# A change to a kernel

A Trainium2 kernel in raw Bass. Each change is traced through the code before it is run; then its result is given, and at the end why.

## The inputs

From the reference program:

~~~python
kernel_name = 'mk_macaron_d1_jaxref_r8_ca2da3'
_drawn_inputs = setup_inputs
def setup_inputs(seed: int=0):
    np.random.seed(seed)
    _w = jnp.asarray
    def _L0_attn_setup():
        import jax, jax.numpy as jnp
        import numpy as np
        HEADS = 16
        def _split_heads(t, h):
            b, y, hd = t.shape
            d = hd // h
            return t.reshape(b, y, h, d).transpose(0, 2, 1, 3).reshape(b * h, y, d)
        def _merge_heads(t, b, h):
            bh, y, d = t.shape
            return t.reshape(b, h, y, d).transpose(0, 2, 1, 3).reshape(b, y, h * d)
        key = jax.random.key(seed)
        ks = jax.random.split(key, 5)
        B, S, D = (8, 512, 128)
        scale = 1.0 / np.sqrt(D)
        x = jax.random.normal(ks[0], (B, S, D), dtype=jnp.float32)
        Wq = jax.random.normal(ks[1], (D, D), dtype=jnp.float32) * scale
        Wk = jax.random.normal(ks[2], (D, D), dtype=jnp.float32) * scale
        Wv = jax.random.normal(ks[3], (D, D), dtype=jnp.float32) * scale
        Wo = jax.random.normal(ks[4], (D, D), dtype=jnp.float32) * scale
        return {'x': x, 'Wq': Wq, 'Wk': Wk, 'Wv': Wv, 'Wo': Wo}
    _L0_attn_in = _L0_attn_setup()
    def _L0_ffn_setup():
        import jax, jax.numpy as jnp
        import numpy as np
        B, S, DIM = (4, 256, 128)
        E, K, HID = (8, 2, 512)
        key = jax.random.key(seed)
        ks = jax.random.split(key, 8)
        init = lambda k, sh: jax.random.normal(k, sh, jnp.float32) * 0.02
        return {'x': jax.random.normal(ks[0], (B, S, DIM), jnp.float32), 'gate_w': init(ks[1], (DIM, E)), 'gate_b': jnp.zeros((E,), jnp.float32), 'w1': init(ks[2], (E, DIM, HID)), 'b1': jnp.zeros((E, HID), jnp.float32), 'w2': init(ks[3], (E, HID, DIM)), 'b2': jnp.zeros((E, DIM), jnp.float32), 'ws1': init(ks[4], (DIM, HID)), 'bs1': jnp.zeros((HID,), jnp.float32), 'ws2': init(ks[5], (HID, DIM)), 'bs2': jnp.zeros((DIM,), jnp.float32)}
    _L0_ffn_in = _L0_ffn_setup()
    _d = {'L0_attn_x': _L0_attn_in['x'], 'L0_attn_Wq': _L0_attn_in['Wq'], 'L0_attn_Wk': _L0_attn_in['Wk'], 'L0_attn_Wv': _L0_attn_in['Wv'], 'L0_attn_Wo': _L0_attn_in['Wo'], 'L0_ffn_gate_w': _L0_ffn_in['gate_w'], 'L0_ffn_gate_b': _L0_ffn_in['gate_b'], 'L0_ffn_w1': _L0_ffn_in['w1'], 'L0_ffn_b1': _L0_ffn_in['b1'], 'L0_ffn_w2': _L0_ffn_in['w2'], 'L0_ffn_b2': _L0_ffn_in['b2'], 'L0_ffn_ws1': _L0_ffn_in['ws1'], 'L0_ffn_bs1': _L0_ffn_in['bs1'], 'L0_ffn_ws2': _L0_ffn_in['ws2'], 'L0_ffn_bs2': _L0_ffn_in['bs2']}
    _x0 = _d['L0_attn_x']
    _d['L0_attn_x'] = jax.random.normal(jax.random.fold_in(jax.random.key(seed), 1), (32, 256, 128), dtype=_x0.dtype)
    del _x0
    return _d
def setup_inputs(seed=0):
    import zlib
    import numpy as np
    out = dict(_drawn_inputs(seed))
    spreads = {'L0_ffn_gate_b': (0.0, 0.1),
     'L0_ffn_b1': (0.0, 0.416),
     'L0_ffn_b2': (0.0, 0.1),
     'L0_ffn_bs1': (0.0, 0.317),
     'L0_ffn_bs2': (0.0, 0.1)}
    factors = {}
    for name, (base, spread) in spreads.items():
        noise = np.random.default_rng([zlib.crc32(name.encode()), seed]).standard_normal(out[name].shape)
        drawn = base * np.exp(spread * noise) if base else spread * noise
        out[name] = jnp.asarray(drawn.astype(out[name].dtype))
    for name, factor in factors.items():
        out[name] = (out[name] * factor).astype(out[name].dtype)
    return out
~~~

## The kernel

This version passes the check below. Parts that the changes do not touch are left out, as marked.

~~~python
from contextlib import ExitStack
import numpy as np
import concourse.bass as bass
from concourse import mybir
F32 = mybir.dt.float32
BF16 = mybir.dt.bfloat16
I32 = mybir.dt.int32
ALU = mybir.AluOpType
ACT = mybir.ActivationFunctionType
AX = mybir.AxisListType
P = 128
HEAD = 8
EPS = 1e-5
ROOT_SEED = 0x5F3759DF
ROOT_ROUNDS = 3
BIG = 3.0e38
TILES = 8
HALF = TILES // 2
SEQS = TILES // 2
CHUNK = TILES * P
BT = 4
BLOCK = BT * P
UNIT = P
PAIR = 2 * UNIT
PAIRS = BLOCK // PAIR
UNITS = BLOCK // UNIT
RING = 4
STAGED = 4
AHEAD = 5
PER_GROUP = 4
GROUPS = ((0, 0, 2), (0, 2, 2), (1, 0, 4), (2, 0, 4), (3, 0, 2), (3, 2, 2))
ORDER = (("S", 0, 0, 8), ("R", 0), ("R", 1), ("R", 2), ("S", 1, 0, 8), ("S", 2, 0, 4), ("R", 3), ("R", 4),
         ("R", 5), ("S", 2, 4, 8), ("S", 3, 0, 8))
START = ((-12, -8, -4, 0), (8, 15, 22, 29), (50, 62, 74, 86), (98, 110, 122, 134), (163, 168, 176, 184), (191, 196, 201, 208))
FIRST_FFN = dict(stats1=-4, norm1=0, turn1=1, split=1, low=1, gate=1, route=2, gate_tanh=2, rank=3, take_ranks=3, slots=4, weights=4,
                 count=5, table=5, share=2)
SECOND_ROUTE = dict(stats1=0, norm1=1, turn1=3, split=3, gate=4, low=5, route=6, gate_tanh=6, rank=7, take_ranks=8, slots=8,
                    weights=9, count=9, table=10, share=6)
MIDDLE = dict(combine0=0, combine1=1, stats0=2, norm0=3, gram=5, ga=6, scores=7, soft1=8, head_tanh=8, turn0a=8, soft2=9, turn0b=9,
              ct=10, weff=11, out=12, att_add=13, stats1=13, norm1=14, turn1=15, split=15, gate=16, low=16, route=17, gate_tanh=18,
              rank=19, take_ranks=20, slots=20, weights=20, count=20, table=20, share=17)
LAST = dict(combine0=0, combine1=1)
PLANS = (FIRST_FFN, SECOND_ROUTE, MIDDLE, MIDDLE, LAST, LAST)
EXPERT_AT = (-12, -7, -5, -3, -1, 2, 4, 6, 8)
BIAS_AT = -10
STORE_AT = ((178, 186, 202, 204), (206, 210, 214, 220))
SENDS = (("f", 0, 0), ("f", 0, 1), ("f", 0, 2), ("f", 0, 3), ("f", 1, 0), ("f", 1, 1), ("f", 1, 2),
         ("f", 1, 3), ("g", 2, 0), ("g", 2, 1), ("g", 2, 2), ("f", 2, 0), ("g", 2, 3), ("f", 2, 1),
         ("f", 2, 2), ("g", 3, 0), ("f", 2, 3), ("g", 3, 1), ("g", 3, 2), ("f", 3, 0), ("g", 3, 3),
         ("f", 3, 1), ("f", 3, 2), ("f", 3, 3), ("g", 4, 0), ("g", 4, 1), ("g", 4, 2), ("g", 4, 3),
         ("g", 5, 0), ("g", 5, 1), ("g", 5, 2), ("g", 5, 3))
def macaron_block(nc, x, wq, wk, wv, wo, gate_w, gate_b, w1, b1, w2, b2, ws1, bs1, ws2, bs2, out):
    batch, seq, dim = x.shape
    experts, _, hidden = w1.shape
    HC = hidden // P
    NX = experts + 1
    SH = experts
    tokens = batch * seq
    chunks = tokens // CHUNK
    assert dim == P and seq == 2 * P and HC == 4 and chunks == 2 * PER_GROUP
    K2 = 2 * TILES
    HALF_SCALE = float(0.5 / np.sqrt(HEAD))
    group_tokens = [count * CHUNK for _, _, count in GROUPS]
    CAP = [t + UNIT for t in group_tokens]
    RT = [(2 * t - experts) // UNIT + experts for t in group_tokens]
    NB = [-(-r // UNITS) for r in RT]
    ODD_BLOCKS = experts // UNITS
    NP = [b * PAIRS for b in NB]
    LONE = ODD_BLOCKS * UNITS
    ALONE = [(b - ODD_BLOCKS) * PAIRS for b in NB]
    base, first_entry, rows = [], [], 0
    for j in range(len(GROUPS)):
        base.append(rows)
        first_entry.append(sum(ALONE[:j]) + j * LONE)
        rows += experts * CAP[j] + PAIR
    SHARED_ROWS = rows
    XROWS = SHARED_ROWS + 4 * PER_GROUP * CHUNK
    NU = sum(ALONE) + len(GROUPS) * LONE
    NPM = max(NP)
    RTM = NPM + LONE
    BLOCKS = []
    for what in ORDER:
        if what[0] == "S":
            BLOCKS += [("S", what[1], i) for i in range(what[2], what[3])]
        else:
            BLOCKS += [("R", what[1], i) for i in range(NB[what[1]])]
    TOTAL = len(BLOCKS)
    FIRST_STEP = min(min(START[0]) + PLANS[0]["stats1"], -2 * AHEAD) // 2
    LAST_STEP = max(TOTAL, max(STORE_AT[1]) // 2 + 1)
    with ExitStack() as ctx:
        def sb(name, shape, dt=F32):
            return ctx.enter_context(nc.sbuf_tensor(name, shape, dt))
        def sem(name):
            return ctx.enter_context(nc.semaphore(name))
        def psum(name, shape, dt=F32):
            return ctx.enter_context(nc.psum_tensor(name, shape, dt))
        xbuf = nc.dram_tensor("slots_in", [XROWS, 2 * P], BF16, kind="Internal").ap()
        ybuf = [nc.dram_tensor(f"slots_out{j}", [NB[j] * BLOCK, P], F32, kind="Internal").ap() for j in range(len(GROUPS))]
        X = sb("X", [P, chunks * TILES, P])
        w1h = sb("w1h", [P, NX, hidden], BF16)
        w1l = sb("w1l", [P, NX, hidden], BF16)
        w2h = sb("w2h", [P, NX, HC * P], BF16)
        w2l = sb("w2l", [P, NX, HC * P], BF16)
        b1row = sb("b1row", [NX * HC, P])
        b1t = sb("b1t", [P, NX * HC])
        b2x = sb("b2x", [3 * 32, P])
        b2m = sb("b2m", [3 * 32, P])
        b2p = sb("b2p", [3 * 32, 3, P], BF16)
        b2rep = sb("b2rep", [3 * 32, BT, P], BF16)
        sel = sb("sel", [3 * 32, NX, P], BF16)
        wst = sb("wst", [P, STAGED, 2, hidden])
        watt = sb("watt", [P, 4, P])
        wqT = sb("wqT", [P, P])
        wkT = sb("wkT", [P, P])
        woT = sb("woT", [P, P])
        gw = sb("gw", [P, experts])
        gb = sb("gb", [P, experts])
        idf = sb("idf", [P, P])
        onesb = sb("onesb", [P, P], BF16)
        upper = sb("upper", [P, P], BF16)
        mask = sb("mask", [P, P])
        rev = sb("rev", [P, experts])
        ecap = {cap: sb(f"ecap{cap}", [P, experts]) for cap in sorted(set(CAP))}
        tri = sb("tri", [P, experts, experts])
        nidx = sb("nidx", [1, NPM])
        lidx = sb("lidx", [1, LONE])
        second = sb("second", [1, LONE // 2, 2])
        zero = sb("zero", [P, 2, 2 * P], BF16)
        xT = sb("xT", [P, RING, 2, BLOCK], BF16)
        g32 = sb("g32", [P, 2, HC, BLOCK])
# ... lines 131 to 183 left out
        padf = sb("padf", [1, experts])
        padrow = sb("padrow", [1, len(GROUPS), experts], I32)
        cnt_i = sb("cnt_i", [P, experts], I32)
        nb_i = sb("nb_i", [P, 2, experts], I32)
# ... lines 188 to 205 left out
        c0 = psum("c0", [P, HALF, P])
# ... lines 207 to 222 left out
        xn_turned, xnT_ready = sem("xn_turned"), sem("xnT_ready")
# ... lines 224 to 228 left out
        sums_ready, count_done, count_taken = sem("sums_ready"), sem("count_done"), sem("count_taken")
# ... lines 230 to 238 left out
        def feed(L, s):
            return L * PER_GROUP + s
        def pass_no(L, s):
            return (L - 2) * PER_GROUP + s
        def chunk_of(L, s):
            return s + (L % 2) * PER_GROUP
        def group_of(L, s):
            return [j for j, (l, a, count) in enumerate(GROUPS) if l == L and a <= s < a + count][0]
        def closes_group(L, s):
            l, a, count = GROUPS[group_of(L, s)]
            return s == a + count - 1
        def norm_no(L, s, which):
            if L < 2:
                return feed(L, s)
            return 2 * PER_GROUP + 2 * pass_no(L, s) + which
        def due(h):
            found = []
            for L in range(len(PLANS)):
                for s in range(PER_GROUP):
                    names = [name for name, at in PLANS[L].items() if START[L][s] + at == h]
                    if names:
                        found.append((L, s, names))
            return found
        def routed(n):
            return BLOCKS[n][0] == "R"
        def routed_until(n):
            return sum(1 for m in range(n) if routed(m))
        def shared_until(n):
            return n - routed_until(n)
        def opens_group(n):
            return n < TOTAL and routed(n) and BLOCKS[n][2] == 0
        def entries(n):
            _, j, i = BLOCKS[n]
            pure = NB[j] - ODD_BLOCKS
            if i < pure:
                return [first_entry[j] + i * PAIRS + h for h in range(PAIRS)]
            return [first_entry[j] + ALONE[j] + (i - pure) * UNITS + h for h in range(UNITS)]
        def landed(n):
            return sum(16 * (len(entries(m)) if routed(m) else 1) for m in range(n % RING, n + 1, RING))
        def stores_until(r, slot):
            return 16 * len(range(slot, r, RING))
        def wait_apart(eng, sem, value):
            eng.wait_ge(sem, value)
            eng.sem_inc(passed, 1)
        def top_half(values):
            return values.bitcast(BF16).rearrange("p (n h) -> p n h", h=2)[:, :, 1]
        def top_halves(values):
            return values.bitcast(BF16).rearrange("p j (n h) -> p j n h", h=2)[:, :, :, 1]
        def by_tile(rows):
            return rows.rearrange("(t p) d -> p t d", p=P)
        def look_up(eng, table, n, most):
            return nc.values_load(table[0:1, bass.ds(n, 1)], engines=[eng.engine], min_val=0, max_val=most,
                                  skip_runtime_bounds_check_because="the table is built from counts that bound its values")
        def sent(eng, L, s):
            f = feed(L, s)
            eng.wait_ge(scattered[f % 2], 16 * K2 * (f // 2 + 1))
        def shared_kept(eng, L, s):
            f = feed(L, s)
            eng.wait_ge(shared_stored[f % 2], 16 * (f // 2 + 1))
        def rows_free(eng, L, s):
            f = feed(L, s)
            if f >= 2:
                sent(eng, (f - 2) // PER_GROUP, (f - 2) % PER_GROUP)
                shared_kept(eng, (f - 2) // PER_GROUP, (f - 2) % PER_GROUP)
        block = ctx.enter_context(nc.Block())
        @block.sync
        def _(sp):
            def load_x(c):
                sp.dma_start(X[:, c * TILES:(c + 1) * TILES, :].rearrange("p (b j) d -> p b j d", b=SEQS),
                             x_v[c]).then_inc(xload[min(c, PER_GROUP)], 16)
            def load_expert(n):
                e = SH if n == 0 else n - 1
                if n >= STAGED:
                    sp.wait_ge(w_lo, 2 * (n - STAGED + 1))
                sp.dma_start(wst[:, n % STAGED, 0, :], ws1 if e == SH else w1[e]).then_inc(wload[n % STAGED], 16)
                sp.dma_start(wst[:, n % STAGED, 1, :].rearrange("p (j d) -> p j d", j=HC),
                             (ws2 if e == SH else w2[e]).rearrange("(j p) d -> p j d", p=P)).then_inc(wload[n % STAGED], 16)
            def store_shared(L, s):
                f = feed(L, s)
                wait_apart(sp, split_lo, f + 1)
                row = SHARED_ROWS + f * CHUNK
                sp.dma_start(by_tile(xbuf[row:row + CHUNK, :]), xhl[:, f % 2, :, :]).then_inc(shared_stored[f % 2], 16)
            def load_block(n):
                slot = n % RING
                kind, a, i = BLOCKS[n]
                if n >= RING:
                    wait_apart(sp, up_done, HC * (n - RING + 1))
                if kind == "S":
                    assert (a, i // 2) in shared_out
                    shared_kept(sp, a, i // 2)
                    row = SHARED_ROWS + a * PER_GROUP * CHUNK + i * BLOCK
                    sp.dma_start_transpose(xT[:, slot, :, :], xbuf[row:row + BLOCK, :]).then_inc(block_in[slot], 16)
                else:
                    if i == 0:
                        pad_slots(a)
                        l, s0, count = GROUPS[a]
                        for s in range(max(s0, s0 + count - 2), s0 + count):
                            sent(sp, l, s)
                    own = entries(n)
                    span = BLOCK // len(own)
                    for h, at in enumerate(own):
                        row = look_up(sp, rtab, at, XROWS - PAIR)
                        sp.dma_start_transpose(xT[:, slot, :, h * span:(h + 1) * span], xbuf[bass.ds(row, span), :])\
                            .then_inc(block_in[slot], 16)
            def store_block(n):
                r = routed_until(n)
                _, j, i = BLOCKS[n]
                wait_apart(sp, y_ready, r + 1)
                sp.dma_start(by_tile(ybuf[j][i * BLOCK:(i + 1) * BLOCK, :]), yout[:, r % RING, :, :])\
                    .then_inc(y_stored[r % RING], 16)
            def pad_slots(j):
                sp.wait_ge(table_ready, j + 1)
                for e in range(experts):
                    row = look_up(sp, padrow[:, j, :], e, XROWS - PAIR)
                    sp.dma_start(xbuf[bass.ds(row, UNIT), :], zero[:, 0, :])\
                        .then_inc(padded, 16)
                sp.wait_ge(padded, 16 * experts * (j + 1))
            def store_chunk(L, s):
                c = chunk_of(L, s)
                wait_apart(sp, combined, pass_no(L, s) + 1)
                last_add = max(n for n in range(TOTAL) if BLOCKS[n] == ("S", L - 2, 2 * s + 1))
                sp.wait_ge(y_added, shared_until(last_add + 1))
                for b in range(SEQS):
                    src = X[:, bass.ds(c * TILES + 2 * b, 2), :]
                    dst = out[bass.ds(c * SEQS + b, 1)].rearrange("a (p j) d -> (a p) j d", j=2)
                    sp.dma_start(dst, src).then_inc(stored, 16)
            load_x(0)
            sp.dma_start(gw[:, :], gate_w).then_inc(gload, 16)
            sp.dma_start(gb[:, :], gate_b.rearrange("(a e) -> a e", a=1).to_broadcast([P, experts])).then_inc(gload, 16)
            load_x(1)
            load_expert(0)
            sp.wait_ge(b2_zeroed, 1)
            for r in range(0, 3 * 32, 32):
                sp.dma_start(b2x[r:r + experts, :], b2).then_inc(b2_loaded, 16)
                sp.dma_start(b2x[r + experts:r + NX, :], bs2.rearrange("(a d) -> a d", a=1)).then_inc(b2_loaded, 16)
            sp.dma_start(b1row[0:experts * HC, :], b1.rearrange("e (j p) -> (e j) p", p=P)).then_inc(aload, 16)
            sp.dma_start(b1row[experts * HC:NX * HC, :], bs1.rearrange("(j p) -> j p", p=P)).then_inc(aload, 16)
            for n, w in enumerate((wq, wk, wv, wo)):
                sp.dma_start(watt[:, n, :], w).then_inc(aload, 16)
            load_x(2)
            for n in range(1, STAGED):
                load_expert(n)
            shared_out = set()
            def parts(h):
                for L, s, at in due(h):
                    if "share" in at:
                        store_shared(L, s)
                        shared_out.add((L, s))
                        if (L, s) == (0, 0):
                            for c in range(3, chunks):
                                load_x(c)
                            sp.wait_ge(const_ready, 3)
                            for j in range(len(GROUPS)):
                                row = base[j] + experts * CAP[j]
                                sp.dma_start(xbuf[row:row + PAIR, :].rearrange("(p j) d -> p j d", j=2), zero[:, :, :])\
                                    .then_inc(zero_ready, 16)
                for L in (4, 5):
                    for s in range(PER_GROUP):
                        if STORE_AT[L - 4][s] == h:
                            store_chunk(L, s)
                for n in range(STAGED, NX):
                    if EXPERT_AT[n - STAGED] + 1 == h:
                        load_expert(n)
            for n in range(FIRST_STEP, LAST_STEP):
                parts(2 * n)
                if 0 <= n < TOTAL and routed(n) and opens_group(n + AHEAD):
                    store_block(n)
                if 0 <= n + AHEAD < TOTAL:
                    if opens_group(n + AHEAD) and BLOCKS[n + AHEAD][1] == 0:
                        sp.wait_ge(zero_ready, 16 * len(GROUPS))
                    load_block(n + AHEAD)
                if 0 <= n < TOTAL and routed(n) and not opens_group(n + AHEAD):
                    store_block(n)
                parts(2 * n + 1)
            sp.wait_ge(stored, 16 * SEQS * chunks)
            for t in range(RING):
                sp.wait_ge(y_stored[t], stores_until(routed_until(TOTAL), t))
                sp.wait_ge(block_in[t], landed(TOTAL - RING + (t - TOTAL) % RING))
        @block.gpsimd
        def _(pool):
            order = [0]
            def put(inst):
                order[0] += 1
                inst.then_inc(pool_order, 1)
            def settle():
                pool.wait_ge(pool_order, order[0])
            put(pool.memset(idf[:, :], 0.0))
            settle()
            pool.affine_select(out=idf[:, :], in_=idf[:, :], compare_op=ALU.not_equal, fill=1.0, base=0,
                               pattern=[[-1, P]], channel_multiplier=1).then_inc(const_ready, 1)
            put(pool.memset(upper[:, :], 0.0))
            put(pool.iota(rev[:, :], [[-1, experts]], base=experts, channel_multiplier=0, allow_small_or_imprecise_dtypes=True))
            for cap in ecap:
                put(pool.iota(ecap[cap][:, :], [[cap, experts]], base=0, channel_multiplier=0, allow_small_or_imprecise_dtypes=True))
            put(pool.memset(asum[:, :], 0.0))
            put(pool.memset(onesb[:, :], 1.0))
            settle()
            put(pool.affine_select(out=upper[:, :], in_=upper[:, :], compare_op=ALU.is_ge, fill=1.0, base=0,
                                   pattern=[[-1, P]], channel_multiplier=1))
            settle()
            pool.memset(zero[:, :, :], 0.0).then_inc(const_ready, 1)
            put(pool.memset(mask[:, :], 1.0))
            put(pool.memset(tri[:, :, :], 1.0))
            put(pool.memset(sel[:, :, :], 0.0))
            put(pool.iota(nidx[:, :], [[1, NPM]], base=0, channel_multiplier=0, allow_small_or_imprecise_dtypes=True))
            put(pool.iota(lidx[:, :], [[-1, LONE]], base=LONE - 1, channel_multiplier=0, allow_small_or_imprecise_dtypes=True))
            put(pool.iota(second[:, :, :], [[0, LONE // 2], [UNIT, 2]], base=0, channel_multiplier=0,
                          allow_small_or_imprecise_dtypes=True))
            settle()
            put(pool.affine_select(out=tri[:, :, :], in_=tri[:, :, :], compare_op=ALU.is_ge, fill=0.0, base=0,
                                   pattern=[[1, experts], [-1, experts]], channel_multiplier=0))
            mk = mask[:, :].rearrange("p (k i) -> p k i", i=HEAD)
            put(pool.affine_select(out=mk, in_=mk, compare_op=ALU.is_ge, fill=0.0, base=0,
                                   pattern=[[-HEAD, P // HEAD], [0, HEAD]], channel_multiplier=1))
            for r in range(0, 3 * 32, 32):
                settle()
                put(pool.affine_select(out=sel[:, :, :], in_=sel[:, :, :], compare_op=ALU.not_equal, fill=1.0, base=-r,
                                       pattern=[[-1, NX], [0, P]], channel_multiplier=1))
            settle()
            pool.affine_select(out=mk, in_=mk, compare_op=ALU.is_ge, fill=0.0, base=HEAD - 1,
                               pattern=[[HEAD, P // HEAD], [0, HEAD]], channel_multiplier=-1).then_inc(const_ready, 1)
            def scatter(L, s):
                f = feed(L, s)
                pool.wait_ge(split_lo, f + 1)
                wait_apart(pool, idx_ready, f + 1)
                for a in range(K2):
                    pool.indirect_dma_start(xbuf[:, :], bass.IndirectOffsetOnAxis(idx[:, f % 2, a:a + 1], 0),
                                            xhl[:, f % 2, a % TILES, :], None).then_inc(scattered[f % 2], 16)
            def gather(L, s):
                k = pass_no(L, s)
                c = chunk_of(L, s)
                j = group_of(L - 2, s)
                pool.wait_ge(table_ready, j + 1)
                if k >= 2:
                    pool.wait_ge(combined, k - 1)
                end = max(n for n in range(TOTAL) if BLOCKS[n][:2] == ("R", j)) + 1
                for t in range(RING):
                    wait_apart(pool, y_stored[t], stores_until(routed_until(end), t))
                for a in range(K2):
                    pool.indirect_dma_start(yg[:, k % 2, a, :], None, ybuf[j][:, :],
                                            bass.IndirectOffsetOnAxis(gix[:, c, a:a + 1], 0))\
                        .then_inc(gathered[k % 2][a // TILES], 16)
            for what, L, s in SENDS:
                if what == "f":
                    scatter(L, s)
                else:
                    gather(L, s)
            for i in range(2):
                pool.wait_ge(scattered[i], 16 * K2 * 2 * PER_GROUP)
        @block.tensor
        def _(pe):
            class Issued:
                turns = 0
                gates = 0
                ranks = 0
                counts = 0
            def bank_free():
                if Issued.gates:
                    pe.wait_ge(assign_ready, Issued.gates)
                if Issued.ranks:
                    pe.wait_ge(ranks_taken, Issued.ranks)
                if Issued.counts:
                    pe.wait_ge(count_taken, Issued.counts)
            def turn_attention_weights():
                pe.wait_ge(aload, 16 * 6)
                for n, m in enumerate((0, 1, 3)):
                    pe.transpose(yps[0][:, n, :], watt[:, m, :], idf[:, :])
                pe.transpose(yps[0][:, 3, 0:NX * HC], b1row[:, :], idf[0:NX * HC, 0:NX * HC]).then_inc(wT_ready, 1)
            def turn_half(n, h, bank):
                pe.wait_ge(xn_ready, n + 1)
                if h == 0:
                    bank_free()
                elif bank is c0:
                    bank_free()
                    pe.wait_ge(xnT_ready, n * 2 + 1)
                for t in range(HALF):
                    last = pe.transpose(bank[:, t, :], xn[:, n % 2, h * HALF + t, :], idf[:, :])
                last.then_inc(xn_turned, 1)
                Issued.turns += 1
            def gate(n):
                pe.wait_ge(xnT_ready, n * 2 + 2)
                for t in range(TILES):
                    last = pe.matmul(c0[:, 0, t * experts:(t + 1) * experts], xnT[:, t * P:(t + 1) * P], gw[:, :],
                                     start=True, stop=True)
                last.then_inc(gate_done, 1)
                Issued.gates += 1
            def rank(f):
                pe.wait_ge(assign_ready, f + 1)
                assert Issued.gates == f + 1
                o = c0[:, 0, 0:TILES * experts].rearrange("p (t e) -> p t e", t=TILES)
                pe.matmul(o, upper[:, :], assign[:, :, :], start=True, stop=False)
                pe.matmul(o, onesb[:, :], asum[:, :].unsqueeze(1).to_broadcast([P, TILES, experts]), start=False, stop=False)
                for t in range(1, TILES):
                    last = pe.matmul(o[:, t:, :], onesb[:, :], assign[:, 0:TILES - t, :], start=False, stop=t == TILES - 1)
                last.then_inc(rank_done, 1)
                Issued.ranks += 1
            def count(j):
                pe.wait_ge(sums_ready, j + 1)
                pe.wait_ge(xnT_ready, Issued.turns)
                pe.matmul(c0[:, 0, 0:experts], onesb[:, :], asum[:, :], start=True, stop=True).then_inc(count_done, 1)
                Issued.counts += 1
            def att_gram(n):
                pe.wait_ge(xn_ready, n + 1)
                for b in range(SEQS):
                    for j in range(2):
                        v = xn[:, n % 2, 2 * b + j, :]
                        last = pe.matmul(c1[:, b, :], v, v, start=j == 0, stop=j == 1)
                last.then_inc(gram_done, 1)
            def att_product(ready, t, lhsT, rhs, done):
                pe.wait_ge(ready, t + 1)
                for b in range(SEQS):
                    last = pe.matmul(c1[:, b, :], lhsT[:, b, :], rhs, start=True, stop=True)
                last.then_inc(done, 1)
            def att_out(n, t):
                pe.wait_ge(weff_sb, t + 1)
                pe.wait_ge(xnT_ready, n * 2 + 2)
                for h, bank in enumerate((c0, c1)):
                    for a in range(HALF):
                        tile = h * HALF + a
                        last = pe.matmul(bank[:, a, :], xnT[:, tile * P:(tile + 1) * P], weff[:, tile // 2, :],
                                         start=True, stop=True)
                    last.then_inc(att_done, 1)
            def expert_of(n):
                if not routed(n):
                    return [SH]
                return [look_up(pe, etab, at, SH) for at in entries(n)]
            def at_expert(weights, e, cols):
                return weights[:, bass.ds(e, 1), cols].rearrange("p a d -> p (a d)")
            def up(n, es):
                slot = n % RING
                span = BLOCK // len(es)
                pe.wait_ge(block_in[slot], landed(n))
                for j in range(HC):
                    bank = hps[j]
                    cols = slice(j * P, (j + 1) * P)
                    if n >= 1:
                        pe.wait_ge(gelu_done, (n - 1) * HC + j + 1)
                    for h, e in enumerate(es):
                        own = slice(h * span, (h + 1) * span)
                        pe.matmul(bank[:, own], at_expert(w1h, e, cols), xT[:, slot, 0, own], start=True, stop=False)
                        pe.matmul(bank[:, own], at_expert(w1h, e, cols), xT[:, slot, 1, own], start=False, stop=False)
                        last = pe.matmul(bank[:, own], at_expert(w1l, e, cols), xT[:, slot, 0, own], start=False, stop=True)
                    last.then_inc(up_done, 1)
            def down(n, es):
                g = n % 2
                bank = yps[g]
                tiles = BT // len(es)
                if n >= 2 and routed(n - 2):
                    pe.wait_ge(y_ready, routed_until(n - 1))
                elif n >= 2:
                    pe.wait_ge(y_added, shared_until(n - 1))
                for h, e in enumerate(es):
                    own = slice(h * tiles, (h + 1) * tiles)
                    pe.matmul(bank[:, own, :].rearrange("p t d -> p (t d)"), at_expert(sel, e, slice(0, P)),
                              b2rep[:, own, :].rearrange("p t d -> p (t d)"), start=h == 0, stop=False)
                for j in range(HC):
                    pe.wait_ge(lo_done, n * HC + (j + 1))
                    cols = slice(j * P, (j + 1) * P)
                    for t in range(BT):
                        e = es[t // tiles]
                        gh = top_half(g32[:, g, j, t * P:(t + 1) * P])
                        pe.matmul(bank[:, t, :], gh, at_expert(w2h, e, cols), start=False, stop=False)
                        pe.matmul(bank[:, t, :], gh, at_expert(w2l, e, cols), start=False, stop=False)
                        last = pe.matmul(bank[:, t, :], gl[:, g, j, t * P:(t + 1) * P], at_expert(w2h, e, cols), start=False,
                                         stop=j == HC - 1 and t == BT - 1)
                last.then_inc(down_done, 1)
            def parts(h):
                for L, s, at in due(h):
                    f, t_ = feed(L, s), pass_no(L, s)
                    n0, n1 = norm_no(L, s, 0), norm_no(L, s, 1)
                    if "gram" in at:
                        att_gram(n0)
                    if "ga" in at:
                        att_product(gram_sb, t_, gram, wkT[:, :], a_done)
                    if "scores" in at:
                        att_product(a_sb, t_, gA, wqT[:, :], scores_done)
                    if "turn0a" in at:
                        turn_half(n0, 0, c0)
                    if "turn0b" in at:
                        turn_half(n0, 1, c0)
                    if "ct" in at:
                        att_product(prob_ready, t_, prob, watt[:, 2, :], ct_done)
                    if "weff" in at:
                        att_product(ct_sb, t_, cT, woT[:, :], weff_done)
                    if "out" in at:
                        att_out(n0, t_)
                    if "turn1" in at:
                        turn_half(n1, 0, c0)
                        turn_half(n1, 1, c1)
                    if "gate" in at:
                        if f == 0:
                            pe.wait_ge(gload, 32)
                        gate(n1)
                        if f == 0:
                            turn_attention_weights()
                    if "rank" in at:
                        if f == 0:
                            pe.wait_ge(const_ready, 2)
                        rank(f)
                    if "count" in at and closes_group(L, s):
                        count(group_of(L, s))
            pe.wait_ge(const_ready, 1)
            experts_of = {}
            for n in range(FIRST_STEP, LAST_STEP):
                if 0 <= n + 2 < TOTAL:
                    if n + 2 == 0:
                        pe.wait_ge(w_lo, 2)
                        pe.wait_ge(b2_ready, 3)
                        pe.wait_ge(const_ready, 3)
                        pe.wait_ge(wT_sb, 4)
                    if opens_group(n + 2):
                        pe.wait_ge(table_ready, BLOCKS[n + 2][1] + 1)
                        pe.wait_ge(w_lo, 2 * NX)
                    experts_of[n + 2] = expert_of(n + 2)
                    up(n + 2, experts_of[n + 2])
                parts(2 * n)
                if 0 <= n + 1 < TOTAL:
                    down(n + 1, experts_of[n + 1])
                parts(2 * n + 1)
        @block.scalar
        def _(act):
            def weights_high(n):
                e = SH if n == 0 else n - 1
                act.wait_ge(wload[n % STAGED], 32 * (n // STAGED + 1))
                act.activation(w1h[:, e, :], wst[:, n % STAGED, 0, :], ACT.Copy).then_inc(w_hi, 1)
                act.activation(w2h[:, e, :], wst[:, n % STAGED, 1, :], ACT.Copy).then_inc(w_hi, 1)
            def take_attention_weights():
                act.wait_ge(wT_ready, 1)
                for n, m in enumerate((wqT, wkT, woT)):
                    act.activation(m[:, :], yps[0][:, n, :], ACT.Copy).then_inc(wT_sb, 1)
                act.activation(b1t[:, :], yps[0][:, 3, 0:NX * HC], ACT.Copy).then_inc(wT_sb, 1)
            def normalise(c, n, lows):
                g = n % 2
                act.wait_ge(rstd_ready, n + 1)
                if n >= 2:
                    act.wait_ge(xn_turned, 2 * (n - 1))
                    act.wait_ge(split_lo, lows)
                for t in range(TILES):
                    last = act.activation(xn[:, g, t, :], X[:, c * TILES + t, :], ACT.Identity, bias=nmr[:, g, t:t + 1],
                                          scale=rstd[:, g, t:t + 1])
                last.then_inc(xn_ready, 1)
            def split_high(L, s, n):
                f = feed(L, s)
                act.wait_ge(xn_ready, n + 1)
                rows_free(act, L, s)
                act.activation(xhl[:, f % 2, :, 0:P], xn[:, n % 2, :, :], ACT.Copy).then_inc(split_hi, 1)
            def take_xnT(n, h, bank):
                act.wait_ge(xn_turned, n * 2 + (h + 1))
                act.activation(xnT[:, h * HALF * P:(h + 1) * HALF * P], bank[:, :, :].rearrange("p t d -> p (t d)"), ACT.Copy)\
                    .then_inc(xnT_ready, 1)
            def take(done, t, dst, kept):
                act.wait_ge(done, t + 1)
                act.activation(dst[:, :, :], c1[:, :, :], ACT.Copy).then_inc(kept, 1)
            def gate_tanh(f):
                act.wait_ge(dlog_ready, f + 1)
                act.activation(edl[:, :], dlog[:, :], ACT.Tanh, scale=0.5).then_inc(edl_ready, 1)
            def head_tanh(t):
                act.wait_ge(hd_ready, t + 1)
                act.activation(hth[:, :, :], hd2[:, :, :], ACT.Tanh, scale=HALF_SCALE).then_inc(exp_ready, 1)
            def gelus(n):
                es = [look_up(act, etab, at, SH) for at in entries(n)] if routed(n) else [SH]
                span = BLOCK // len(es)
                for j in range(HC):
                    act.wait_ge(up_done, n * HC + (j + 1))
                    if j == 0 and n >= 2:
                        act.wait_ge(down_done, n - 1)
                    for h, e in enumerate(es):
                        own = slice(h * span, (h + 1) * span)
                        last = act.activation(g32[:, n % 2, j, own], hps[j][:, own], ACT.Gelu,
                                              bias=b1t[:, bass.ds(e * HC + j, 1)])
                    last.then_inc(gelu_done, 1)
            def take_y(n):
                r = routed_until(n)
                act.wait_ge(down_done, n + 1)
                if r >= RING:
                    act.wait_ge(y_stored[r % RING], stores_until(r, r % RING))
                act.activation(yout[:, r % RING, :, :], yps[n % 2][:, :, :], ACT.Copy).then_inc(y_ready, 1)
            def parts(h):
                for L, s, at in due(h):
                    f, t_ = feed(L, s), pass_no(L, s)
                    n0, n1 = norm_no(L, s, 0), norm_no(L, s, 1)
                    if "norm0" in at:
                        normalise(chunk_of(L, s), n0, f - 1)
                    if "norm1" in at:
                        normalise(chunk_of(L, s), n1, f if L >= 2 else f - 1)
                    if "gram" in at:
                        take(gram_done, t_, gram, gram_sb)
                    if "ga" in at:
                        take(a_done, t_, gA, a_sb)
                    if "turn0a" in at:
                        take_xnT(n0, 0, c0)
                    if "head_tanh" in at:
                        head_tanh(t_)
                    if "turn0b" in at:
                        take_xnT(n0, 1, c0)
                    if "ct" in at:
                        take(ct_done, t_, cT, ct_sb)
                    if "weff" in at:
                        take(weff_done, t_, weff, weff_sb)
                    if "split" in at:
                        split_high(L, s, n1)
                    if "turn1" in at:
                        take_xnT(n1, 0, c0)
                        take_xnT(n1, 1, c1)
                    if "gate_tanh" in at:
                        if f == 0:
                            take_attention_weights()
                        gate_tanh(f)
                for n in range(NX):
                    if EXPERT_AT[n] == h:
                        weights_high(n)
            for n in range(FIRST_STEP, LAST_STEP):
                if 0 <= n + 2 < TOTAL:
                    if opens_group(n + 2):
                        act.wait_ge(table_ready, BLOCKS[n + 2][1] + 1)
                    gelus(n + 2)
                parts(2 * n)
                if 0 <= n + 1 < TOTAL and routed(n + 1):
                    take_y(n + 1)
                parts(2 * n + 1)
        @block.vector
        def _(dve):
            class Order:
                n = 0
            def step(inst):
                Order.n += 1
                inst.then_inc(dve_order, 1)
            def settle():
                dve.wait_ge(dve_order, Order.n)
            def weights_low(n):
                e = SH if n == 0 else n - 1
                dve.wait_ge(w_hi, 2 * n + 2)
                dve.tensor_tensor(w1l[:, e, :], wst[:, n % STAGED, 0, :], w1h[:, e, :], ALU.subtract).then_inc(w_lo, 1)
                dve.tensor_tensor(w2l[:, e, :], wst[:, n % STAGED, 1, :], w2h[:, e, :], ALU.subtract).then_inc(w_lo, 1)
# ... lines 773 to 785 left out
            def tile_of(c, t):
                return X[:, bass.ds(c * TILES + t, 1), :].rearrange("p a d -> p (a d)")
# ... lines 788 to 810 left out
            def split_low(f, n):
                dve.wait_ge(split_hi, f + 1)
                dve.tensor_tensor(xhl[:, f % 2, :, P:2 * P], xn[:, n % 2, :, :], xhl[:, f % 2, :, 0:P], ALU.subtract)\
                    .then_inc(split_lo, 1)
            def over_e(ap):
                return ap.unsqueeze(2).to_broadcast([P, TILES, experts])
            def over_t(ap):
                return ap.unsqueeze(1).to_broadcast([P, TILES, experts])
            def choose(k, src):
                step(dve.reduce_max(m12[:, k, :], src, AX.X))
                settle()
                step(dve.tensor_tensor(cand[:, :, :], src, over_e(m12[:, k, :]), ALU.is_ge))
                settle()
                step(dve.tensor_tensor(cand[:, :, :], cand[:, :, :], over_t(rev[:, :]), ALU.mult))
                settle()
                step(dve.reduce_max(first[:, :], cand[:, :, :], AX.X))
                settle()
                step(dve.tensor_tensor(oh[:, k, :, :], over_t(rev[:, :]), over_e(first[:, :]), ALU.is_equal))
                settle()
            def gate_values():
                return c0[:, 0, 0:TILES * experts].rearrange("p (t e) -> p t e", t=TILES)
            def route(f):
# ... lines 833 to 843 left out
                dve.tensor_tensor(dlog[:, :], m12[:, 1, :], m12[:, 0, :], ALU.subtract).then_inc(dlog_ready, 1)
            def take_ranks(f, j):
                dve.wait_ge(rank_done, f + 1)
                dve.tensor_tensor(rk[:, :, :], gate_values(), over_t(ecap[CAP[j]][:, :]), ALU.add).then_inc(ranks_taken, 1)
                dve.wait_ge(assign_ready, f + 1)
                step(dve.reduce_sum(arow[:, :], assign[:, :, :].rearrange("p t e -> p e t"), AX.X))
                settle()
                step(dve.tensor_tensor(asum[:, :], asum[:, :], arow[:, :], ALU.add))
            def slots(L, s, j):
                f = feed(L, s)
                rows_free(dve, L, s)
# ... lines 855 to 858 left out
                settle()
                here = pos[:, bass.ds(s - GROUPS[j][1], 1), :]
                step(dve.reduce_sum(here.rearrange("p a (k t) -> p (a k) t", k=2), pick[:, :, :, :], AX.X))
                settle()
                dve.tensor_scalar(idx[:, f % 2, :], here.rearrange("p a k -> p (a k)"), float(base[j]), None, ALU.add)\
                    .then_inc(idx_ready, 1)
            def weights(c, f):
                dve.wait_ge(edl_ready, f + 1)
                step(dve.tensor_scalar(wts[:, 0, bass.ds(c * TILES, TILES)], edl[:, :], -0.25, 0.25, ALU.mult, ALU.add))
                step(dve.tensor_scalar(wts[:, 1, bass.ds(c * TILES, TILES)], edl[:, :], 0.25, 0.25, ALU.mult, ALU.add))
            def note_sums():
                settle()
                dve.tensor_copy(arow[:, 0:1], asum[:, 0:1]).then_inc(sums_ready, 1)
            def table(j):
                def bc(ap, n):
                    return ap.unsqueeze(1).to_broadcast([ap.shape[0], n, experts])
                L, s0, nch = GROUPS[j]
                np_, rt = NP[j], NP[j] + LONE
                start = ecap[CAP[j]]
# ... lines 878 to 925 left out
                def twice(values):
                    return values.unsqueeze(2).to_broadcast([1, LONE // 2, 2])
                def by_two(values):
                    return values.rearrange("a (q h) -> a q h", h=2)
                step(dve.tensor_copy(etab[:, at:at + alone], en[:, 0:alone]))
                step(dve.tensor_copy(rtab[:, at:at + alone], rowe[:, 0:alone]))
                step(dve.tensor_tensor(by_two(etab[:, mixed]), twice(en[:, alone:np_]), by_two(en[:, np_:rt]), ALU.min))
                step(dve.tensor_tensor(rowh[:, :, :], twice(rowe[:, alone:np_]), second[:, :, :], ALU.add))
                settle()
                step(dve.tensor_tensor(by_two(rtab[:, mixed]), rowh[:, :, :], by_two(rowe[:, np_:rt]), ALU.min))
                step(dve.tensor_copy(bounds[:, :, 0], start[:, :]))
                step(dve.scalar_tensor_tensor(bounds[:, :, 1], pairs, float(PAIR), start[:, :], ALU.mult, ALU.add))
# ... lines 938 to 948 left out
                def all_of(values):
                    return values.rearrange("p e k -> p (e k)").unsqueeze(1).to_broadcast([P, n, 2 * experts])
# ... lines 951 to 977 left out
            def add_shared(n):
                _, L, i = BLOCKS[n]
                dve.wait_ge(down_done, n + 1)
                settle()
                at = chunk_of(L, i // 2) * TILES + i % 2 * BT
                xa = X[:, at:at + BT, :]
                dve.scalar_tensor_tensor(xa, yps[n % 2][:, :, :], 0.5, xa, ALU.mult, ALU.add).then_inc(y_added, 1)
                Added.n += 1
            def att_soft1(t):
                dve.wait_ge(scores_done, t + 1)
                step(dve.tensor_tensor(gm[:, :, :], c1[:, :, :], mask[:, :].unsqueeze(1).to_broadcast([P, SEQS, P]), ALU.mult))
                settle()
                step(dve.reduce_sum(hd[:, :, :], gm[:, :, :].rearrange("p b (k i) -> p b i k", i=HEAD), AX.X))
                settle()
                step(dve.reduce_max(hmx[:, :], hd[:, :, :], AX.X))
                settle()
                dve.tensor_tensor(hd2[:, :, :], hd[:, :, :], hmx[:, :].unsqueeze(2).to_broadcast([P, SEQS, HEAD]), ALU.subtract)\
                    .then_inc(hd_ready, 1)
# ... lines 996 to 1014 left out
            def att_add(c, t):
                for h, bank in enumerate((c0, c1)):
                    dve.wait_ge(att_done, t * 2 + (h + 1))
                    xa = X[:, bass.ds(c * TILES + h * HALF, HALF), :]
                    dve.tensor_tensor(xa, bank[:, :, :], xa, ALU.add).then_inc(att_added, 1)
                wait_apart(dve, att_added, t * 2 + 2)
            def split_block(n):
                g = n % 2
                for j in range(HC):
                    dve.wait_ge(gelu_done, n * HC + (j + 1))
                    dve.tensor_tensor(gl[:, g, j, :], g32[:, g, j, :], top_half(g32[:, g, j, :]), ALU.subtract).then_inc(lo_done, 1)
            def parts(h):
                for L, s, at in due(h):
                    f, t_, c = feed(L, s), pass_no(L, s), chunk_of(L, s)
                    n0, n1 = norm_no(L, s, 0), norm_no(L, s, 1)
                    if "combine0" in at:
                        combine_choice(L, s, 0)
                    if "combine1" in at:
                        combine_choice(L, s, 1)
                    if "stats0" in at:
                        stats(c, n0)
                    if "soft1" in at:
                        att_soft1(t_)
                    if "soft2" in at:
                        att_soft2(t_)
                    if "att_add" in at:
                        att_add(c, t_)
                    if "stats1" in at:
                        if L == 0:
                            dve.wait_ge(xload[s], 16)
                        elif f == PER_GROUP:
                            dve.wait_ge(xload[PER_GROUP], 16 * PER_GROUP)
                        stats(c, n1)
                    if "low" in at:
                        split_low(f, n1)
                    if "route" in at:
                        route(f)
                    if "take_ranks" in at:
                        take_ranks(f, group_of(L, s))
                    if "slots" in at:
                        slots(L, s, group_of(L, s))
                    if "weights" in at:
                        weights(c, f)
                    if "count" in at and closes_group(L, s):
                        note_sums()
                    if "table" in at and closes_group(L, s):
                        table(group_of(L, s))
                for n in range(NX):
                    if EXPERT_AT[n] == h:
                        weights_low(n)
                if BIAS_AT == h:
                    split_bias()
            dve.memset(b2x[:, :], 0.0).then_inc(b2_zeroed, 1)
            for n in range(FIRST_STEP, LAST_STEP):
                if 0 <= n < TOTAL and not routed(n):
                    add_shared(n)
                parts(2 * n)
                if 0 <= n + 2 < TOTAL:
                    split_block(n + 2)
                parts(2 * n + 1)
_INS = ['L0_attn_x', 'L0_attn_Wq', 'L0_attn_Wk', 'L0_attn_Wv', 'L0_attn_Wo', 'L0_ffn_gate_w', 'L0_ffn_gate_b',
        'L0_ffn_w1', 'L0_ffn_b1', 'L0_ffn_w2', 'L0_ffn_b2', 'L0_ffn_ws1', 'L0_ffn_bs1', 'L0_ffn_ws2', 'L0_ffn_bs2']
def kernel(**inputs):
# ... lines 1078 to 1083 left out
    for name in _INS:
        a = _np.ascontiguousarray(inputs[name])
        arrays[f"in_{name}_dram"] = a
        args.append(nc.dram_tensor(f"in_{name}_dram", a.shape, _mybir.dt.from_np(a.dtype), kind="ExternalInput").ap())
    shape = arrays["in_L0_attn_x_dram"].shape
    args.append(nc.dram_tensor("out_0_dram", shape, _mybir.dt.float32, kind="ExternalOutput").ap())
# ... lines 1090 to 1093 left out
~~~

## The check

Each version is built for the chip and then run in the instruction-level simulator with its race detector on. The run must end, and the outputs must be finite and agree with the reference within bounds. A version can fail by a data race, a semaphore race, a deadlock, NaN or inf, wrong values, a read of memory that it has not written, or a refusal by the build. The simulator fills memory that was never written with NaN and refuses most reads of bytes that still belong to an earlier tile.

## Change 1, to the kernel above

~~~diff
--- before.py
+++ after.py
@@ -27,27 +27,29 @@
 RING = 4
 STAGED = 4
 AHEAD = 5
+HEAD_AHEAD = 3
+HEAD_STEPS = 7
 PER_GROUP = 4
-GROUPS = ((0, 0, 2), (0, 2, 2), (1, 0, 4), (2, 0, 4), (3, 0, 2), (3, 2, 2))
-ORDER = (("S", 0, 0, 8), ("R", 0), ("R", 1), ("R", 2), ("S", 1, 0, 8), ("S", 2, 0, 4), ("R", 3), ("R", 4),
-         ("R", 5), ("S", 2, 4, 8), ("S", 3, 0, 8))
-START = ((-12, -8, -4, 0), (8, 15, 22, 29), (50, 62, 74, 86), (98, 110, 122, 134), (163, 168, 176, 184), (191, 196, 201, 208))
+GROUPS = ((0, 0, 2), (0, 2, 2), (1, 0, 4), (2, 0, 2), (2, 2, 2), (3, 0, 2), (3, 2, 2))
+ORDER = (("S", 0, 0, 8), ("R", 0), ("R", 1), ("S", 1, 0, 2), ("R", 2), ("S", 1, 2, 8), ("R", 3), ("R", 4),
+         ("S", 2, 0, 4), ("R", 5), ("R", 6), ("S", 2, 4, 8), ("S", 3, 0, 8))
+START = ((-12, -8, 0, 4), (10, 18, 26, 34), (46, 60, 72, 84), (106, 118, 130, 142), (148, 153, 164, 176), (180, 187, 204, 210))
 FIRST_FFN = dict(stats1=-4, norm1=0, turn1=1, split=1, low=1, gate=1, route=2, gate_tanh=2, rank=3, take_ranks=3, slots=4, weights=4,
-                 count=5, table=5, share=2)
+                 count=7, table=7, share=2)
 SECOND_ROUTE = dict(stats1=0, norm1=1, turn1=3, split=3, gate=4, low=5, route=6, gate_tanh=6, rank=7, take_ranks=8, slots=8,
                     weights=9, count=9, table=10, share=6)
 MIDDLE = dict(combine0=0, combine1=1, stats0=2, norm0=3, gram=5, ga=6, scores=7, soft1=8, head_tanh=8, turn0a=8, soft2=9, turn0b=9,
               ct=10, weff=11, out=12, att_add=13, stats1=13, norm1=14, turn1=15, split=15, gate=16, low=16, route=17, gate_tanh=18,
-              rank=19, take_ranks=20, slots=20, weights=20, count=20, table=20, share=17)
+              rank=19, take_ranks=20, slots=20, weights=20, count=22, table=22, share=17)
 LAST = dict(combine0=0, combine1=1)
 PLANS = (FIRST_FFN, SECOND_ROUTE, MIDDLE, MIDDLE, LAST, LAST)
 EXPERT_AT = (-12, -7, -5, -3, -1, 2, 4, 6, 8)
 BIAS_AT = -10
-STORE_AT = ((178, 186, 202, 204), (206, 210, 214, 220))
+STORE_AT = ((168, 172, 208, 210), (214, 216, 220, 224))
 SENDS = (("f", 0, 0), ("f", 0, 1), ("f", 0, 2), ("f", 0, 3), ("f", 1, 0), ("f", 1, 1), ("f", 1, 2),
-         ("f", 1, 3), ("g", 2, 0), ("g", 2, 1), ("g", 2, 2), ("f", 2, 0), ("g", 2, 3), ("f", 2, 1),
+         ("g", 2, 0), ("f", 1, 3), ("g", 2, 1), ("g", 2, 2), ("f", 2, 0), ("g", 2, 3), ("f", 2, 1),
          ("f", 2, 2), ("g", 3, 0), ("f", 2, 3), ("g", 3, 1), ("g", 3, 2), ("f", 3, 0), ("g", 3, 3),
-         ("f", 3, 1), ("f", 3, 2), ("f", 3, 3), ("g", 4, 0), ("g", 4, 1), ("g", 4, 2), ("g", 4, 3),
+         ("f", 3, 1), ("g", 4, 0), ("g", 4, 1), ("f", 3, 2), ("g", 4, 2), ("f", 3, 3), ("g", 4, 3),
          ("g", 5, 0), ("g", 5, 1), ("g", 5, 2), ("g", 5, 3))
 def macaron_block(nc, x, wq, wk, wv, wo, gate_w, gate_b, w1, b1, w2, b2, ws1, bs1, ws2, bs2, out):
     batch, seq, dim = x.shape
@@ -399,15 +401,19 @@
                 for n in range(STAGED, NX):
                     if EXPERT_AT[n - STAGED] + 1 == h:
                         load_expert(n)
+            loaded = 0
             for n in range(FIRST_STEP, LAST_STEP):
                 parts(2 * n)
-                if 0 <= n < TOTAL and routed(n) and opens_group(n + AHEAD):
+                until = min(n + (HEAD_AHEAD if n < HEAD_STEPS else AHEAD) + 1, TOTAL)
+                early = any(opens_group(m) for m in range(loaded, until))
+                if 0 <= n < TOTAL and routed(n) and early:
                     store_block(n)
-                if 0 <= n + AHEAD < TOTAL:
-                    if opens_group(n + AHEAD) and BLOCKS[n + AHEAD][1] == 0:
+                while loaded < until:
+                    if opens_group(loaded) and BLOCKS[loaded][1] == 0:
                         sp.wait_ge(zero_ready, 16 * len(GROUPS))
-                    load_block(n + AHEAD)
-                if 0 <= n < TOTAL and routed(n) and not opens_group(n + AHEAD):
+                    load_block(loaded)
+                    loaded += 1
+                if 0 <= n < TOTAL and routed(n) and not early:
                     store_block(n)
                 parts(2 * n + 1)
             sp.wait_ge(stored, 16 * SEQS * chunks)
~~~

### Trace

1. The diff, hunk by hunk.
- `HEAD_AHEAD`, `HEAD_STEPS`: new constants for the SP load loop only.
- `GROUPS`: L=2 splits in two, so 7 groups. This touches `base`, `first_entry`, `XROWS`, `ybuf`, `padrow` and the table lengths.
- `ORDER`: S1 is split around R2, and S2 0..4 follows R4.
- `START`, `STORE_AT`, `SENDS`: new timing.
- `FIRST_FFN`: count and table move from 5 to 7. `MIDDLE`: count and table move from 20 to 22. This moves the `c0` write in `count` and the `c0` read behind `count_taken`.
- SP loop: a `while loaded < until` loop replaces one load per step. It touches `xT`, `block_in` and `store_block`.

2. Sizes. A 2-chunk group has RT = 4088//128 + 8 = 39 and NB = 10. A 4-chunk group has 63 + 8 = 71 and NB = 18. TOTAL = 6·10 + 18 + 32 = 110. Blocks: S0 0–7, R0 8–17, R1 18–27, S1 28–29, R2 30–47, S1 48–53, R3 54–63, R4 64–73, S2 74–77, R5 78–87, R6 88–97, S2 98–101, S3 102–109. NU goes from 176 to 184 and `padrow` gains 32 bytes, so growth is tiny. CAP still takes the values 2176 and 4224, so `ecap` has the same keys. XROWS becomes 156416, exact in fp32. `zero_ready` receives one increment of 16 per group, and the wait is `16 * len(GROUPS)` = 112 on both sides.

3. Does the SP loop load before its source exists? At n=-3, `until`=1: block 0 needs share (0,0), which was at h=-10. At n=1 block 4 needs (0,2), share h=0+2=2, and `parts(2)` runs just before. At n=3 block 6 needs (0,3), share h=6, again just before. At n=5 block 8 opens R0: table 0 is at h=-8+7=-1. The assert on `shared_out` holds. At n=7 `until`=13, so blocks 10, 11 and 12 go out; block 12 waits `up_done` 4·9, and up(8) is issued by PE at step 6. A middle trip, n=49, loads block 54, which waits up(50), issued at PE step 48. The last trips stop at 110. `early` covers the opening block, so at n=25 `store_block(25)` precedes the opening of block 30. No starvation is found.

4. Can the send order lock up? Pool runs `("g",2,0)` before `("f",1,3)`. The gather waits for R0's stores, ending with block 17 near h=34; `idx_ready` for f=7 comes at 34+8=42; R2 opens on SP at n=25, h=50. Later: `("g",3,0)` needs block 47, near h=94, and `("f",2,3)` follows at 104, in time for R4's load at n=59, h=118. `("g",4,1)` needs combined 8, at 143, before `("f",3,2)` at 150. `("f",3,3)` at 162 comes before R6's load at n=83, h=166. No cycle appears. Stores: (4,0) at 168 follows block 75; (5,3) at 224 falls in n=112, below LAST_STEP 113.

5. Expert weights: R0 reaches PE at n=6, h=12, and `EXPERT_AT` ends at 8, so `w_lo` reaches 18. That closes.

6. Bank `c0` holds turned tiles, gates, ranks, counts and the first half of `att_out`. Its reuse after a count is guarded in `bank_free`: `pe.wait_ge(count_taken, Issued.counts)`. Only `turn_half` calls `bank_free`. Question: after each `count`, is the next PE writer of `c0` always a `turn_half`?
- count(0) at h=-1; next is turn1 of (0,2) at 1, guarded.
- count(1) at 4+7=11; next is turn1 of (1,0) at 13, guarded.
- count(2) at 34+9=43; next is turn0a of (2,0) at 54, guarded.
- count(3), closing (2,1): 60+22=82. Chunk (2,2) starts at 72: turn0a 80, turn0b 81, ct 82, weff 83, out 84. The next `c0` writer is `att_out` at 84, which is not guarded.
- count(4) at 106; turn0a of (3,0) at 114, guarded.
- count(5), closing (3,1): 118+22=140. Chunk (3,2) starts at 130: turn0b 139, out 142. Not guarded again.

Before the change, (3,1) counted at 110+20=130, and (3,2) had turn0a at 122+8=130, later in the same `parts` because s=2 follows s=1; `bank_free` stood between.

7. Is h=84 ordered by other means? `att_out` waits `weff_sb, t + 1` and `xnT_ready, n * 2 + 2`. The second is met by ACT's copies at 80 and 81. `weff_sb` comes from ACT after `weff_done`, which follows `ct_sb`, `ct_done` and `prob_ready`; `prob_ready` belongs to the softmax at DVE h=81 (soft2, left out). DVE issues `note_sums` and `table(3)` only at h=82, after it. None of these waits covers the read of the counts.

8. PE work between the two: n=41 runs count, ct, down(42), weff; n=42 runs up(44), then out at 84, then down(43). down(42) waits `lo_done` up to 43·4, which `split_block(42)` gave at DVE step 40, before the table. up(44) waits `gelu_done` of block 43, and ACT's `gelus(43)` waits `down_done` 42, which is down(41). down(42) also waits `y_ready` for block 40. `block_in` for block 44 comes from SP at step 39. The first later DVE signal, `split_block(43)`, is consumed by down(43), after `att_out`. So no chain leads from DVE's read of the counts to PE's write.

9. Do the bytes meet? `count` writes `c0[:, 0, 0:experts]`, and `att_out` starts with `bank[:, 0, :]` of `c0`, all 128 partitions: same bytes, same bank. The reading line in `table` is left out, but `count_taken` is waited on in PE precisely to protect that read, and `count_done` is raised for it; `table` is the only counting work on DVE after `note_sums`. Issue order cannot help: the Trainium skill's "Trainium Architecture — The Big Picture" says engines run in parallel and meet only through semaphores. "PSUM — Partial Sum Buffer" adds that a TensorE write and a VectorE access in one bank and quadrant at once raise a collision error, without arbitration.

10. Other `c0`/`c1` neighbours. Gram of (2,2) at 77 follows turn1 of (2,1) at 75; ACT runs `take_xnT` for s=1 before `normalise` for s=2 in h=75, and `att_gram` waits `xn_ready`, which closes it. The rank of (2,1) at 79 is guarded by turn0a at 80. `count` itself waits `xnT_ready, Issued.turns`, so turn0b at 81 has been copied out.

11. Weighing: loads, sends, groups and sizes hold up. The fault is the missing order between DVE's read of count(3) in `c0` and `att_out` at h=84, repeated at h=142. In time the read probably comes early, since PE does several products in between, so values could well be right; a detector that asks for an ordering would still report it. Forecast: a data race on PSUM `c0`. The residual doubt is that the reading line is not printed.

Verdict before the run: it fails with a data race (chance of passing: 22 in 100).

### Result

The version failed with a data race.

~~~text
PsumBankConflict: PSUM bank conflict (core 0): PE WRITE(c0) and the earlier DVE READ(c0) both use PSUM bank 6, partitions 0-31, and nothing orders them: the earlier instruction is DVE instruction #1043 and engine PE is only synchronized with DVE instructions through #1042.
Prior Instruction I-34135 : DVE TensorCopy wait:S[count_done]>=4 out=[dt.float32@cnt_set:[[8, 128], [1, 8]]] in=[dt.float32@c0_set:[[512, 128], [1, 8]]]  update:S[count_taken]++1
Current Instruction I-12968 :  PE Matmult wait:S[xnT_ready]>=26 out=[dt.float32@c0_set:[[512, 128], [1, 128]]] in=[dt.float32@weff_set:[[512, 128], [1, 128]], dt.float32@xnT_set:[[1024, 128], [1, 128]]] start_tensor_calc=True stop_tensor_calc=True tile_size=(128, 128) tile_position=(0, 0) 
~~~

## Trying a fix

Steps 6 to 9 found this fault. `count_done` >= 4 marks count(3); DVE #1043 is its read, raising `count_taken`, while PE is synchronized only through #1042. The Matmult reading `weff` is `att_out`'s first `c0` write. A repair can put a wait for `count_taken` before it; h=142 repeats the slip.

~~~diff
--- before.py
+++ after.py
@@ -557,4 +557,5 @@
                 last.then_inc(done, 1)
             def att_out(n, t):
+                bank_free()
                 pe.wait_ge(weff_sb, t + 1)
                 pe.wait_ge(xnT_ready, n * 2 + 2)
~~~

`bank_free` in `att_out` waits for `count_taken` of every count issued, at h=84 and h=142 alike. Count(3) precedes it on PE, and DVE's read at h=82 needs no result of this output, so no cycle arises. The gate and rank waits repeat values already met at turn0a. No memory or increment is added. The remaining risk is another fault of the new schedule, perhaps in left-out lines, that the early stop hid. Chance of passing: 80 in 100.

The patched version passed the check.

The patched version passed in the simulator and was not run on a chip. The patch cures the fault: `att_out` now waits for the counts' readback before its first `c0` write. It gives up only the overlap of that write with the readback and keeps the new schedule whole. `gate` and `rank` also write `c0` without a `bank_free()` of their own; in these plans each follows the guarded `turn1` of its chunk, with no `count` between.

## Why change 1 failed

Engines meet only through semaphores, and a TensorE write and a VectorE read in one PSUM bank and quadrant collide; both rules come from the architecture and PSUM pages of the Trainium skill. Before the change, `bank_free` in `turn0a` of (3,2), at 130, stood between the count of (3,1) and `att_out`. A chip would be exposed to the collision error and to wrong counts if the two overlap, and to lost counts if the write lands first; no run on a chip measured how often.

The trace in hindsight. Step 6 decided it, by listing the next `c0` writer after each count; steps 7 and 8 looked for another wait that covers the read and rightly found none.

Step 9 rested on the left-out reading line in `table`, and the message settles that it reads `c0`. Step 7 took the place of `prob_ready` from the left-out `att_soft2`.

The failing run stopped before the second site, count(5) at 140 and `att_out` at 142. The patched version keeps both times, and its `bank_free()` in `att_out` covers that site as well.

To carry over. When a schedule change moves a PSUM write and its readback, list the next TensorE writer of that bank after each occurrence and check that the readback is ordered before it. That order may come from a wait in the writer itself, from an earlier wait on TensorE that covers this readback, or from a chain of waits through other engines. A guard in a different function counts only if it still runs after that occurrence's write and before the next writer.
